# A change to a kernel

A Trainium2 kernel in raw Bass. Each change is traced through the code before it is run; then its result is given, and at the end why.

## The inputs

From the reference program:

~~~python
kernel_name = 'mk_decoder_preln_d1_seqx_r8_0a733c'
~~~

The reference program's inputs, by name, type and shape:

~~~text
x: float32 [32, 64, 512]
ctx_4096: float32 [32, 64, 512]
pos_BxS2: int32 [32, 64]
mask_BxSxS2_ik0: int32 [32, 64, 64]
L0_attn_w_q: float32 [512, 512]
L0_attn_w_k: float32 [512, 512]
L0_attn_w_v: float32 [512, 512]
L0_attn_w_o: float32 [512, 512]
L0_xattn_Wq: float32 [512, 4096]
L0_xattn_Wk: float32 [512, 1024]
L0_xattn_Wv: float32 [512, 1024]
L0_xattn_Wo: float32 [4096, 512]
L0_ffn_gate: float32 [8, 16]
L0_ffn_kernel: float32 [512, 512]
L0_ffn_bias: float32 [512]
L0_ffn_lora_A: float32 [16, 32, 512]
L0_ffn_lora_B: float32 [16, 512, 32]
L0_ffn_lora_A_shared: float32 [32, 512]
L0_ffn_lora_B_shared: float32 [512, 32]
~~~

## The kernel

This version passes the check below. Parts that the changes do not touch are left out, as marked.

~~~python
import numpy as np
import concourse.bass as bass
from concourse import mybir
F32 = mybir.dt.float32
F32R = mybir.dt.float32r
I32 = mybir.dt.int32
ALU = mybir.AluOpType
ACT = mybir.ActivationFunctionType
AX = mybir.AxisListType
P = 128
BATCH, SEQ, HIDDEN = 32, 64, 512
TOKENS = BATCH * SEQ
TILES = TOKENS // P
BLOCK = 512
NB = TOKENS // BLOCK
TPB = BLOCK // P
KC = HIDDEN // P
# ... lines 18 to 22 left out
H2, KVH, D2 = 32, 8, 128
# ... lines 24 to 31 left out
def need(engine, semaphore, value):
    if not isinstance(value, int) or value > 0:
        engine.wait_ge(semaphore, value)
# ... lines 35 to 38 left out
def product3(nc, out, chunks, before=lambda c: None):
# ... lines 40 to 60 left out
    def sb(self, name, shape, dt=F32):
        return self.stack.enter_context(self.nc.sbuf_tensor(self.prefix + name, shape, dt))
    def ps(self, name, shape=(P, 512)):
        return self.stack.enter_context(self.nc.psum_tensor(self.prefix + name, list(shape), F32))
    def sem(self, name):
        return self.stack.enter_context(self.nc.semaphore(self.prefix + name))
# ... lines 67 to 93 left out
def norm_and_values(nc, stack_type, norm1, xt_hi, xt_lo, v1, ident, wv_dram):
    with stack_type() as stack:
# ... lines 96 to 103 left out
        w_in, w_hi, w_ready = m.sem("w_in"), m.sem("w_hi"), m.sem("w_ready")
# ... lines 105 to 141 left out
        def _(dve):
# ... lines 143 to 147 left out
            def body(n, u):
# ... lines 149 to 152 left out
                nc.vector.tensor_tensor(t_lo[u][:, :, :], ps_t[u][:, :].rearrange("p (c n) -> p c n", c=KC),
                                        t_hi[u][:, :, :], ALU.subtract).then_inc(tile_lo, 1)
                if isinstance(n, int) and n == 0:
                    dve.wait_ge(w_hi, 1)
                    nc.vector.tensor_tensor(wv_lo[:, :, :], wv_raw[:, :, :], wv_hi[:, :, :], ALU.subtract).then_inc(w_ready, 1)
# ... lines 158 to 182 left out
def self_attention(nc, stack_type, x, norm2, xt_hi, xt_lo, v1, ident, wq_dram, wk_dram, wo_dram, heads_dram):
    with stack_type() as stack:
        m = Memory(nc, stack, "p3_")
        SCALE = 1.0 / float(np.sqrt(np.float32(D1)))
        ITS = G1 * NB
        UNITS, UB = 4, BLOCK // SEQ // 4
        UNITS_ALL = ITS * UNITS
        BB = BLOCK // SEQ
        raw = {w: m.sb(f"raw_{w}", [P, KC, P]) for w in "qk"}
        w_hi = {w: m.sb(f"w{w}_hi", [P, KC, P], F32R) for w in "qk"}
        w_lo = {w: m.sb(f"w{w}_lo", [P, KC, P], F32R) for w in "qk"}
# ... lines 194 to 211 left out
        raw_in = {w: m.sem(f"raw_in_{w}") for w in "qko"}
        part_hi = {w: m.sem(f"part_hi_{w}") for w in "qko"}
        ready = {w: m.sem(f"ready_{w}") for w in "qko"}
# ... lines 215 to 217 left out
        s_done, s_max, s_shifted = m.sem("s_done"), m.sem("s_max"), m.sem("s_shifted")
# ... lines 219 to 226 left out
        def _(sp):
            sp.dma_start(heads[:, :], heads_dram).then_inc(heads_in, 16)
            for g in range(G1):
                need(sp, ready["q"], g)
                sp.dma_start(raw["q"][:, :, :], wq_dram[:, :, g * P:(g + 1) * P]).then_inc(raw_in["q"], 16)
                need(sp, ready["k"], g)
                sp.dma_start(raw["k"][:, :, :], wk_dram[:, :, g * P:(g + 1) * P]).then_inc(raw_in["k"], 16)
                need(sp, ready["o"], g)
                sp.dma_start(wo_raw[:, :], wo_dram[g * P:(g + 1) * P, :]).then_inc(raw_in["o"], 16)
        def split_hi(act, w, g, after, count):
# ... lines 237 to 239 left out
            nc.scalar.activation(dst, src, ACT.Copy).then_inc(part_hi[w], 1)
        def split_lo(dve, w, g):
# ... lines 242 to 246 left out
            sub.then_inc(ready[w], 1)
        @block.tensor
        def _(pe):
# ... lines 250 to 255 left out
            def scores(n):
                it, u = n // UNITS, n % UNITS
                need(pe, q_spread, it + 1)
                need(pe, k_spread, it + 1)
                need(pe, s_shifted, n - 1)
                for r in range(UB):
                    b = u * UB + r
                    mm = nc.tensor.matmul(ps_s[n % 2][:, r * KSETS * SEQ:(r + 1) * KSETS * SEQ],
                                          q_x[it % 2][:, b, :, :].rearrange("p e q -> p (e q)"),
                                          k_x[it % 2][:, b, :, :].rearrange("p j k -> p (j k)"), start=True, stop=True)
                mm.then_inc(s_done, 1)
            def turn(n):
                need(pe, p_norm, n + 1)
                need(pe, pt_copied, n)
                for i in range(UB * KSETS // 2):
                    tr = nc.tensor.transpose(ps_p[:, i * P:(i + 1) * P], pn[n % 2][:, 2 * i:2 * i + 2, :].rearrange("p j k -> p (j k)"),
                                             ident[:, :])
                tr.then_inc(p_turned, 1)
            def mix(n):
                it, u = n // UNITS, n % UNITS
                need(pe, pt_copied, n + 1)
                if u == 0:
                    need(pe, v_ready, it + 1)
                    need(pe, out_lo, it)
                for r in range(UB):
                    b = u * UB + r
                    for c in range(HPG1 // 2):
                        half, e = c % (KSETS // 2), c // (KSETS // 2)
                        mm = nc.tensor.matmul(ps_o[c * 2 * D1:(c + 1) * 2 * D1, b * SEQ:(b + 1) * SEQ], v_x[it % 2][:, b, c, :],
                                              pt[n % 2][:, r * KSETS // 2 + half, e * SEQ:(e + 1) * SEQ], start=True, stop=True)
                mm.then_inc(pv_done, 1)
            def output(it, pair):
                need(pe, out_lo, it + 1)
                need(pe, ready["o"], group_of(it) + 1)
                need(pe, y_added, it * 2 + pair)
                for t in (2 * pair, 2 * pair + 1):
                    product3(nc, ps_y[:, t % 2, :], [(o_hi[:, t * P:(t + 1) * P], o_lo[:, t * P:(t + 1) * P],
                                                      wo_hi[:, :], wo_lo[:, :])]).then_inc(y_done, 1)
# ... lines 294 to 317 left out
        def _(act):
# ... lines 319 to 332 left out
            def exponentials(n):
                need(act, s_shifted, n + 1)
                need(act, p_norm, n - 1)
                nc.scalar.activation(p[n % 2][:, :, :], s[n % 2][:, :, :], ACT.Exp, scale=SCALE).then_inc(p_exp, 1)
            def copy_turned(n):
                need(act, p_turned, n + 1)
                need(act, pv_done, n - 1)
                nc.scalar.activation(pt[n % 2].rearrange("p i q -> p (i q)"), ps_p[:, :], ACT.Copy).then_inc(pt_copied, 1)
            def outputs_hi(it):
                need(act, pv_done, (it + 1) * UNITS)
                need(act, y_done, it * TPB)
                nc.scalar.activation(o_hi[:, :], ps_o[:, :], ACT.Copy).then_inc(out_hi, 1)
# ... lines 345 to 372 left out
        def _(dve):
            def shift(n):
                sc = ps_s[n % 2][:, :].rearrange("p (j k) -> p j k", k=SEQ)
                need(dve, s_done, n + 1)
                nc.vector.tensor_reduce(mx[n % 2][:, :], sc, AX.X, ALU.max).then_inc(s_max, 1)
                need(dve, s_max, n + 1)
                need(dve, p_exp, n - 1)
                nc.vector.tensor_tensor(s[n % 2][:, :, :], sc, mx[n % 2][:, :].unsqueeze(2).broadcast_to([P, UB * KSETS, SEQ]),
                                        ALU.subtract).then_inc(s_shifted, 1)
            def invert(n):
                need(dve, p_exp, n + 1)
                nc.vector.tensor_reduce(total[n % 2][:, :], p[n % 2][:, :, :], AX.X, ALU.add).then_inc(p_sum, 1)
                need(dve, p_sum, n + 1)
                need(dve, p_norm, n - 1)
                nc.vector.reciprocal(inv[n % 2][:, :], total[n % 2][:, :]).then_inc(p_inv, 1)
            def outputs_lo(it):
                need(dve, out_hi, it + 1)
                nc.vector.tensor_tensor(o_lo[:, :], ps_o[:, :], o_hi[:, :], ALU.subtract).then_inc(out_lo, 1)
# ... lines 391 to 399 left out
            def add(it, pair):
                first = block_of(it) * TPB + 2 * pair
                need(dve, y_done, it * TPB + 2 * pair + 2)
                need(dve, y_added, it * 2 + pair)
                xs = x[:, first:first + 2, :]
                nc.vector.tensor_tensor(xs, ps_y[:, :, :], xs, ALU.add).then_inc(y_added, 1)
                if group_of(it) == G1 - 1:
                    need(dve, y_added, it * 2 + pair + 1)
                    for t in range(2):
                        norm2.collect(nc, first + t)
# ... lines 410 to 441 left out
        def _(pool):
            def normalise_p(n):
                need(pool, p_inv, n + 1)
                need(pool, p_turned, n - 1)
                nc.gpsimd.tensor_tensor(pn[n % 2][:, :, :], p[n % 2][:, :, :], inv[n % 2][:, :].unsqueeze(2).broadcast_to([P, UB * KSETS, SEQ]),
                                        ALU.mult).then_inc(p_norm, 1)
# ... lines 448 to 455 left out
def keys_and_values(nc, stack_type, x, norm1, ident, x_dram, ident_dram, pos_dram, table_dram, ctx_dram, wk_dram, wv_dram,
                    k_scr, v_scr, cos_scr, sin_scr):
    with stack_type() as stack:
        m = Memory(nc, stack, "p1_")
        NKV = KVH * D2
# ... lines 461 to 464 left out
        raw = {w: m.sb(f"raw_{w}", [P, KC, NKV]) for w in "kv"}
        w_hi = {w: m.sb(f"w{w}_hi", [P, KC, NKV], F32R) for w in "kv"}
        w_lo = {w: m.sb(f"w{w}_lo", [P, KC, NKV], F32R) for w in "kv"}
        c_raw = [raw["k"][:, :, 0:BLOCK]] + [raw["v"][:, :, 0:BLOCK]] * (NB - 1)
        c_hi, c_lo = ([m.sb(f"c_{part}{i}", [P, KC, BLOCK], F32R) for i in range(2)] for part in ("hi", "lo"))
        ra, rb = m.sb("ra", [P, BLOCK]), m.sb("rb", [P, BLOCK])
# ... lines 471 to 482 left out
        part_hi, ready = {w: m.sem(f"part_hi_{w}") for w in "kv"}, {w: m.sem(f"ready_{w}") for w in "kv"}
# ... lines 484 to 492 left out
        def _(sp):
            for c in range(KC):
                sp.dma_start(c_raw[0][:, c, :], ctx_dram[:, c, 0:BLOCK]).then_inc(c_in0[c], 16)
                sp.dma_start(raw["v"][:, c, 0:BLOCK], wv_dram[:, c, 0:BLOCK]).then_inc(v_raw_in[c], 16)
            sp.dma_start(ident[:, :], ident_dram).then_inc(id_in, 16)
            for c in range(KC):
                sp.dma_start(raw["v"][:, c, BLOCK:NKV], wv_dram[:, c, BLOCK:NKV]).then_inc(v_raw_in[KC + c], 16)
            sp.wait_ge(c_ready, KC)
            for i in range(KVH):
                sp.dma_start(raw["k"][:, :, i * D2:(i + 1) * D2], wk_dram[:, :, i * D2:(i + 1) * D2]).then_inc(k_raw_in[i // 2], 16)
            def load_tokens(t):
                sp.dma_start(x[:, t, :], x_dram[:, t, :]).then_inc(x_in[t // KVH], 16)
            def store_tables(i):
                out, table = ((cos_scr, cos_t), (sin_scr, sin_t))[i % 2]
                cols = slice(i // 2 * BLOCK, (i // 2 + 1) * BLOCK)
                sp.dma_start(out[:, cols], table[:, cols]).then_inc(tables_out, 16)
# ... lines 509 to 511 left out
            def store_values(b, i):
                need(sp, v_copied, b * KVH + i + 1)
                t, g0 = i % TPB, (i // TPB) * (KVH // NH)
                sp.dma_start(v_scr[g0:g0 + KVH // NH, ds(b, 1), :, t, :].rearrange("g b p d -> p (g b) d"),
                             v_out[i % 2][:, :].rearrange("p (g d) -> p g d", d=D2)).then_inc(v_stored[i % 2], 16)
            def first():
# ... lines 518 to 524 left out
            def load_context(b):
                need(sp, c_ready, b * KC)
                sp.wait_ge(ready["v"], NH * KC)
                sp.dma_start(c_raw[b], ctx_dram[:, :, ds(b * BLOCK, BLOCK)]).then_inc(c_in, 16)
# ... lines 529 to 538 left out
            blocks(first, body)
# ... lines 540 to 544 left out
        def _(pool):
# ... lines 546 to 549 left out
            def body(b):
                for i in range(KVH):
# ... lines 552 to 554 left out
                    nc.gpsimd.tensor_tensor(k_out[i % 2][:, :], ra[:, :], rb[:, :], ALU.add).then_inc(k_added, 1)
            blocks(lambda: body(0), body)
        @block.scalar
        def _(act):
            def context_hi(b, c):
                nc.scalar.activation(c_hi[b % 2][:, c, :], c_raw[b][:, c, :], ACT.Copy).then_inc(c_part, 1)
            def value_weights_hi(n):
                h, c = n // KC, n % KC
                act.wait_ge(v_raw_in[n], 16)
                cols = slice(h * BLOCK, (h + 1) * BLOCK)
                nc.scalar.activation(w_hi["v"][:, c, cols], raw["v"][:, c, cols], ACT.Copy).then_inc(part_hi["v"], 1)
            def key_weights_hi(i):
                act.wait_ge(k_raw_in[i // 2], 32)
                cols = slice(i * D2, (i + 1) * D2)
                nc.scalar.activation(w_hi["k"][:, :, cols], raw["k"][:, :, cols], ACT.Copy).then_inc(part_hi["k"], 1)
            def copy_values(b, i):
                need(act, v_done, b * KVH + i + 1)
                need(act, v_stored[i % 2], (b * (KVH // 2) + i // 2) * 16)
                nc.scalar.activation(v_out[i % 2][:, :], ps_v[i % 2][:, :], ACT.Copy).then_inc(v_copied, 1)
            def first():
# ... lines 575 to 583 left out
                for n in range(2 * NB):
                    act.wait_ge(row_turned, n + 1)
                    dst = (cos_t, sin_t)[n % 2]
                    nc.scalar.activation(dst[:, (n // 2) * BLOCK:(n // 2 + 1) * BLOCK], ps_r[n % 2][:, :], ACT.Copy).then_inc(row_copied, 1)
# ... lines 588 to 599 left out
            blocks(first, body)
        @block.vector
        def _(dve):
            def context_lo(b, c):
                need(dve, c_part, b * KC + c + 1)
                nc.vector.tensor_tensor(c_lo[b % 2][:, c, :], c_raw[b][:, c, :], c_hi[b % 2][:, c, :], ALU.subtract).then_inc(c_ready, 1)
            def value_weights_lo(n):
                h, c = n // KC, n % KC
                dve.wait_ge(part_hi["v"], n + 1)
                cols = slice(h * BLOCK, (h + 1) * BLOCK)
                nc.vector.tensor_tensor(w_lo["v"][:, c, cols], raw["v"][:, c, cols], w_hi["v"][:, c, cols], ALU.subtract).then_inc(ready["v"], 1)
            def key_weights_lo(i):
                dve.wait_ge(part_hi["k"], i + 1)
                cols = slice(i * D2, (i + 1) * D2)
                nc.vector.tensor_tensor(w_lo["k"][:, :, cols], raw["k"][:, :, cols], w_hi["k"][:, :, cols], ALU.subtract).then_inc(ready["k"], 1)
            def rotate(b, i):
                n = b * KVH + i
                need(dve, k_done, n + 1)
                need(dve, k_added, n)
                rotate_terms(nc, ps_k[i % 2], cos_t[:, ds(b * BLOCK, BLOCK)], sin_t[:, ds(b * BLOCK, BLOCK)], ra, rb).then_inc(k_terms, 1)
            def first():
# ... lines 621 to 628 left out
                for i in range(KVH):
                    rotate(0, i)
                    if i < KC:
                        context_lo(1, i)
            def body(b):
                for i in range(KVH):
                    rotate(b, i)
# ... lines 636 to 642 left out
            blocks(first, body)
        @block.tensor
        def _(pe):
            def keys(b, i, before=lambda c: None):
                need(pe, k_terms, b * KVH + i - 1)
                cols = slice(i * D2, (i + 1) * D2)
                product3(nc, ps_k[i % 2][:, :], [(w_hi["k"][:, c, cols], w_lo["k"][:, c, cols], c_hi[b % 2][:, c, :], c_lo[b % 2][:, c, :])
                                                 for c in range(KC)], before).then_inc(k_done, 1)
            def values(b, i, before=lambda c: None):
                need(pe, v_copied, b * KVH + i - 1)
                t, h = i % TPB, i // TPB
                tile, cols = slice(t * P, (t + 1) * P), slice(h * BLOCK, (h + 1) * BLOCK)
                product3(nc, ps_v[i % 2][:, :], [(c_hi[b % 2][:, c, tile], c_lo[b % 2][:, c, tile], w_hi["v"][:, c, cols], w_lo["v"][:, c, cols])
                                                 for c in range(KC)], before).then_inc(v_done, 1)
            def weights_and_context(c):
                pe.wait_ge(c_ready, c + 1)
                pe.wait_ge(ready["v"], c + 1)
            def first():
                values(0, 0, weights_and_context)
                for i in range(1, KVH):
                    if i == TPB:
                        pe.wait_ge(ready["v"], NH * KC)
# ... lines 665 to 667 left out
                for n in range(2 * NB):
                    blk, part = n // 2, n % 2
                    need(pe, row_copied, n - 1)
                    for t in range(TPB):
                        tr = nc.tensor.transpose(ps_r[part][:, t * P:(t + 1) * P], rows[:, blk * TPB + t, part * D2:(part + 1) * D2], ident[:, :])
                    tr.then_inc(row_turned, 1)
                for i in range(KVH):
                    pe.wait_ge(ready["k"], i + 1)
# ... lines 676 to 680 left out
            blocks(first, body)
def cross_attention(nc, stack_type, x, norm2, norm3, xt_hi, xt_lo, cos_t, sin_t, bound, ident, mask_dram, cos_scr, sin_scr,
                    wq_dram, wo_dram, k_scr, v_scr):
    with stack_type() as stack:
        m = Memory(nc, stack, "p4_")
        SCALE = 1.0 / float(np.sqrt(np.float32(D2)))
        ITS, H = KVH * NB, HPG2
        PAIR, UT = 2, TPB // 2
# ... lines 689 to 701 stand in the diff
        xn = [pn[i].rearrange("p j k -> p (j k)") for i in range(2)]
        pt_hi, pt_lo = (m.sb(n, [P, UT, H * SEQ], F32R) for n in ("pt_hi", "pt_lo"))
        mx, total, inv = (m.sb(n, [P, SETS]) for n in ("mx", "total", "inv"))
        o_hi, o_lo = (m.sb(n, [P, UT, H, 2, SEQ], F32R) for n in ("o_hi", "o_lo"))
        ps_s, ps_p = m.ps("ps_s"), m.ps("ps_p")
        ps_q, ps_o, ps_y = ([m.ps(f"{n}{i}") for i in range(2)] for n in ("ps_q", "ps_o", "ps_y"))
# ... lines 708 to 715 stand in the diff
        p_exp, p_sum, p_inv, p_norm, p_turned = (m.sem(n) for n in ("p_exp", "p_sum", "p_inv", "p_norm", "p_turned"))
        pt_part, pt_ready = m.sem("pt_part"), m.sem("pt_ready")
        pv_done, out_hi, out_lo, y_done, y_added = (m.sem(n) for n in ("pv_done", "out_hi", "out_lo", "y_done", "y_added"))
        block = stack.enter_context(nc.Block())
        def tokens(it):
            return slice(it % NB * BLOCK, (it % NB + 1) * BLOCK)
        def output_of(n):
            return n // 2 // NB, n // 2 % NB * TPB + n % 2 * UT
# ... lines 724 to 735 stand in the diff
            sp.dma_start(sin_t[:, :], sin_scr).then_inc(tables_in, 16)
            load_q(0, 2)
# ... lines 738 to 770 stand in the diff
            def scores(n):
                if n >= HALVES:
                    return
                it, half = n // 2, n % 2
                need(pe, q_added, (it + 1) * H)
                need(pe, k_in, (it + 1) * 16)
                need(pe, s_bound, n)
                for j in range(UB):
                    cols = slice((half * UB + j) * SEQ, (half * UB + j + 1) * SEQ)
# ... lines 780 to 786 stand in the diff
                need(pe, pt_ready, n)
                for t in range(UT):
                    for pair in range(PAIR):
                        i = t * PAIR + pair
                        tr = nc.tensor.transpose(ps_p[:, i * P:(i + 1) * P],
                                                 pn[n % 2][:, pair * UB + 2 * t:pair * UB + 2 * t + 2, :].rearrange("p b k -> p (b k)"), ident[:, :])
                tr.then_inc(p_turned, 1)
            def mix(n):
                it, half = n // 2, n % 2
                need(pe, v_ready, it + 1)
                need(pe, pt_ready, n + 1)
                need(pe, out_lo, n)
                for t in range(UT):
                    tile = slice((half * UT + t) * P, (half * UT + t + 1) * P)
                    for i, (v, pt) in enumerate(((v_hi, pt_hi), (v_hi, pt_lo), (v_lo, pt_hi))):
                        for r in range(2):
                            rows = slice(r * SEQ, (r + 1) * SEQ)
                            mm = nc.tensor.matmul(ps_o[r][:, t * H * SEQ:(t + 1) * H * SEQ], v[rows, tile], pt[rows, t, :],
                                                  start=(i == 0), stop=(i == 2))
                mm.then_inc(pv_done, 1)
            def output(n, t):
# ... lines 808 to 816 stand in the diff
                    mm = nc.tensor.matmul(ps_y[t][:, :], ol, w_hi["o"][h][:, :], start=False, stop=(h == H - 1))
                mm.then_inc(y_done, 1)
            def turn_tile(t):
                need(pe, xn_ready, t + 1)
                need(pe, all_lo, t - 1)
                transpose_chunks(nc, ps_t[t % 2], xn[t % 2], ident).then_inc(transposed, 1)
            for t in range(TPB):
                turn_tile(t)
            need(pe, all_lo, TPB)
# ... lines 826 to 848 stand in the diff
        def _(act):
            def load_kv(it):
                if it >= ITS:
                    return
                g, b = it // NB, it % NB
                need(act, s_done, (it - 1) * 2)
                act.dma_start(k_t[it % 2][:, :], k_scr[g, b, :, :]).then_inc(k_in, 16)
                need(act, v_loaded, it * 16)
                need(act, v_ready, it)
                act.dma_start(v_in[:, :], v_scr[g, b, :, :, :].rearrange("p t d -> p (t d)")).then_inc(v_loaded, 16)
            def values_hi(it):
                need(act, v_loaded, (it + 1) * 16)
                need(act, pv_done, it * 2)
                nc.scalar.activation(v_hi[:, :], v_in[:, :], ACT.Copy).then_inc(v_part, 1)
            def exponentials(n):
                if n >= HALVES:
                    return
                need(act, s_shifted, n + 1)
                need(act, p_norm, n)
                nc.scalar.activation(p[:, :, :], s[:, :, :], ACT.Exp, scale=SCALE).then_inc(p_exp, 1)
            def turned_hi(n):
                need(act, p_turned, n + 1)
                need(act, pv_done, n)
                nc.scalar.activation(pt_hi.rearrange("p t q -> p (t q)"), ps_p[:, :], ACT.Copy).then_inc(pt_part, 1)
            def outputs_hi(n):
                if n < 0:
                    return
                need(act, pv_done, n + 1)
                need(act, y_done, n * UT)
                for r in range(2):
                    nc.scalar.activation(o_hi[:, :, :, r, :], ps_o[r][:, :].rearrange("p (t h q) -> p t h q", t=UT, h=H), ACT.Copy).then_inc(out_hi, 1)
            load_kv(0)
            norm2.finish_scalar(nc, act)
            for b, weights in enumerate(((0, 1), (), (2, 3), ())):
                for h in weights:
                    split_q_hi(act, 0, h)
                for t in range(b * TPB, (b + 1) * TPB):
# ... lines 886 to 913 stand in the diff
            def shift(n):
                if n >= HALVES:
                    return
                first = n // 2 % NB * (BLOCK // SEQ) + n % 2 * UB
                limits = bound[:, first:first + UB, :].rearrange("p b k -> p (b k)").unsqueeze(1).broadcast_to([P, PAIR, UB * SEQ])
                need(dve, s_done, n + 1)
# ... lines 920 to 925 left out
                nc.vector.tensor_tensor(s[:, :, :], s[:, :, :], mx[:, :].unsqueeze(2).broadcast_to([P, SETS, SEQ]),
                                        ALU.subtract).then_inc(s_shifted, 1)
            def invert(n):
                need(dve, p_exp, n + 1)
                nc.vector.tensor_reduce(total[:, :], p[:, :, :], AX.X, ALU.add).then_inc(p_sum, 1)
                need(dve, p_sum, n + 1)
                need(dve, p_norm, n)
                nc.vector.reciprocal(inv[:, :], total[:, :]).then_inc(p_inv, 1)
            def rotate(it, h):
                if it >= ITS:
                    return
                k = it * H + h
                need(dve, q_done, k + 1)
                need(dve, q_added, k)
                rotate_terms(nc, ps_q[h % 2], cos_t[:, tokens(it)], sin_t[:, tokens(it)], ra, rb).then_inc(q_terms, 1)
            def turned_lo(n):
                need(dve, pt_part, n + 1)
                nc.vector.tensor_tensor(pt_lo.rearrange("p t q -> p (t q)"), ps_p[:, :], pt_hi.rearrange("p t q -> p (t q)"),
                                        ALU.subtract).then_inc(pt_ready, 1)
            def outputs_lo(n):
                if n < 0:
                    return
                for r in range(2):
                    need(dve, out_hi, 2 * n + r + 1)
                    d = nc.vector.tensor_tensor(o_lo[:, :, :, r, :], ps_o[r][:, :].rearrange("p (t h q) -> p t h q", t=UT, h=H),
                                                o_hi[:, :, :, r, :], ALU.subtract)
                d.then_inc(out_lo, 1)
            def add(n, t):
                if n < 0:
                    return
                g, tile = output_of(n)
                need(dve, y_done, n * UT + t + 1)
                nc.vector.tensor_tensor(x[:, tile + t, :], ps_y[t][:, :], x[:, tile + t, :], ALU.add).then_inc(y_added, 1)
                if g == KVH - 1:
                    need(dve, y_added, n * UT + t + 1)
                    norm3.collect(nc, tile + t)
# ... lines 962 to 966 left out
            for b in range(NB):
                for t in range(b * TPB, (b + 1) * TPB):
# ... lines 969 to 971 left out
                    nc.vector.tensor_tensor(xt_lo[:, :, t * P:(t + 1) * P], ps_t[t % 2][:, :].rearrange("p (c n) -> p c n", c=KC),
                                            xt_hi[:, :, t * P:(t + 1) * P], ALU.subtract).then_inc(all_lo, 1)
                if b == 0:
                    dve.wait_ge(tables_in, 32)
                else:
                    rotate(0, b - 1)
                if b == 2:
                    dve.wait_ge(mask_in, 32)
                    nc.vector.tensor_scalar(bound[:, :, :], bound[:, :, :].bitcast(I32), 0, OPEN, ALU.not_equal, ALU.mult).then_inc(masked, 1)
# ... lines 981 to 1011 stand in the diff
        @block.gpsimd
        def _(pool):
            def normalise_p(n):
                need(pool, p_inv, n + 1)
                need(pool, p_turned, n - 1)
                nc.gpsimd.tensor_tensor(pn[n % 2][:, :, :], p[:, :, :], inv[:, :].unsqueeze(2).broadcast_to([P, SETS, SEQ]),
                                        ALU.mult).then_inc(p_norm, 1)
            def add_terms(it, h):
# ... lines 1020 to 1027 stand in the diff
            for w, h in (("q", 0), ("q", 1), ("q", 2), ("q", 3), ("add", 0), ("add", 1), ("add", 2), ("add", 3)):
                if w == "add":
# ... lines 1030 to 1051 stand in the diff
        GT = TILES // LB
        GTOK = GT * P
        gate, eye = m.sb("gate", [P, NCH, LB]), m.sb("eye", [P, RANK])
        pick = m.sb("pick", [P, NCH, LB, RANK])
        la, lb = m.sb("la", [P, NCH, HIDDEN]), m.sb("lb", [P, NCH, HIDDEN])
        a_all = m.sb("a_all", [P, KC, LB * RANK])
        as_raw = m.sb("as_raw", [P, KC, RANK])
        bs_raw = m.sb("bs_raw", [2 * RANK, HIDDEN])
        a_hi, a_lo = m.sb("a_hi", [P, KC, P], F32R), m.sb("a_lo", [P, KC, P], F32R)
        b_raw = m.sb("b_raw", [RANK, LB, HIDDEN])
        b_hi = [m.sb(f"b_hi{q}", [P, HIDDEN], F32R) for q in range(2)]
        b_lo = [m.sb(f"b_lo{q}", [P, HIDDEN], F32R) for q in range(2)]
        w_raw = m.sb("w_raw", [P, KC, HIDDEN])
        w_hi, w_lo = m.sb("w_hi", [P, KC, HIDDEN], F32R), m.sb("w_lo", [P, KC, HIDDEN], F32R)
        bias = m.sb("bias", [P, HIDDEN])
        xn = [m.sb(f"xn{u}", [P, HIDDEN]) for u in range(2)]
# ... lines 1068 to 1070 left out
        y = [m.sb(f"y{u}", [P, HIDDEN]) for u in range(2)]
        yb = [m.sb(f"yb{u}", [P, HIDDEN]) for u in range(2)]
# ... lines 1073 to 1095 left out
        def _(sp):
# ... lines 1097 to 1104 left out
            sp.dma_start(bias[:, :], bias_dram.broadcast_to([P, HIDDEN])).then_inc(loads["w"], 16)
# ... lines 1106 to 1114 left out
        def _(pool):
# ... lines 1116 to 1118 left out
            def body(n, q):
                for u in range(GT):
# ... lines 1121 to 1123 left out
                    nc.gpsimd.tensor_tensor(yb[u][:, :], y[u][:, :], bias[:, :], ALU.add).then_inc(y_biased, 1)
            groups(pool, body)
        @block.scalar
        def _(act):
            norm3.finish_scalar(nc, act)
            for c in range(KC):
                act.wait_ge(a_done, c + 1)
                nc.scalar.activation(a_all[:, c, :], ps_a[c % 2][:, 0:LB * RANK], ACT.Copy).then_inc(a_copied, 1)
            act.wait_ge(loads["w"], 32)
            nc.scalar.activation(w_hi[:, :, :], w_raw[:, :, :], ACT.Copy).then_inc(w_part, 1)
            act.wait_ge(zeroed, 6)
            act.wait_ge(loads["shared"], 32)
            nc.scalar.activation(a_hi[:, :, RANK:2 * RANK], as_raw[:, :, :], ACT.Copy).then_inc(shared_hi, 1)
            for q in range(2):
                nc.scalar.activation(b_hi[q][RANK:2 * RANK, :], bs_raw[RANK:2 * RANK, :], ACT.Copy).then_inc(shared_hi, 1)
            act.wait_ge(bm_done, 1)
            for b in range(NPC):
                nc.scalar.activation(b_raw[:, b, :], ps_y[0][b * RANK:(b + 1) * RANK, :], ACT.Copy).then_inc(b_copied, 1)
            def rank_parts(n):
                need(act, r_done, n + 1)
                need(act, y_done, n * GT)
                nc.scalar.activation(r_hi[:, :], ps_r[:, 0:GTOK], ACT.Copy).then_inc(rank_hi, 1)
            def body(n, q):
                for u in range(GT):
# ... lines 1148 to 1150 left out
                    nc.scalar.activation(t_hi[q][:, :, u * P:(u + 1) * P], ps_t[u][:, :].rearrange("p (c n) -> p c n", c=KC), ACT.Copy).then_inc(tile_hi, 1)
                need(act, r_done, n)
                nc.scalar.activation(a_hi[:, :, 0:RANK], a_all[:, :, ds(n * RANK, RANK)], ACT.Copy).then_inc(ag_hi, 1)
                need(act, y_done, (n - 1) * GT)
                nc.scalar.activation(b_hi[q][0:RANK, :].unsqueeze(1), b_raw[:, ds(n, 1), :], ACT.Copy).then_inc(bg_hi, 1)
# ... lines 1156 to 1162 left out
        def _(dve):
# ... lines 1164 to 1176 left out
            nc.vector.tensor_tensor(w_lo[:, :, :], w_raw[:, :, :], w_hi[:, :, :], ALU.subtract).then_inc(w_ready, 1)
            dve.wait_ge(zeroed, 6)
            dve.wait_ge(shared_hi, 3)
            nc.vector.tensor_tensor(a_lo[:, :, RANK:2 * RANK], as_raw[:, :, :], a_hi[:, :, RANK:2 * RANK], ALU.subtract).then_inc(shared_ready, 1)
            for q in range(2):
                nc.vector.tensor_tensor(b_lo[q][RANK:2 * RANK, :], bs_raw[RANK:2 * RANK, :], b_hi[q][RANK:2 * RANK, :],
                                        ALU.subtract).then_inc(shared_ready, 1)
# ... lines 1184 to 1186 left out
            def rank_parts(n):
                need(dve, rank_hi, n + 1)
                nc.vector.tensor_tensor(r_lo[:, :], ps_r[:, 0:GTOK], r_hi[:, :], ALU.subtract).then_inc(rank_lo, 1)
            def add(n):
                for u in range(GT):
                    t = n * GT + u
                    need(dve, y_done, t + 1)
                    need(dve, y_biased, t - 1)
                    nc.vector.tensor_tensor(y[u][:, :].unsqueeze(1), ps_y[u][:, :].unsqueeze(1), x[:, ds(t, 1), :], ALU.add).then_inc(y_added, 1)
            def body(n, q):
# ... lines 1197 to 1199 left out
                for u in range(GT):
                    t = n * GT + u
                    need(dve, tile_hi, t + 1)
                    nc.vector.tensor_tensor(t_lo[q][:, :, u * P:(u + 1) * P], ps_t[u][:, :].rearrange("p (c n) -> p c n", c=KC),
                                            t_hi[q][:, :, u * P:(u + 1) * P], ALU.subtract).then_inc(tile_lo, 1)
                need(dve, ag_hi, n + 1)
                nc.vector.tensor_tensor(a_lo[:, :, 0:RANK], a_all[:, :, ds(n * RANK, RANK)], a_hi[:, :, 0:RANK], ALU.subtract).then_inc(ag_ready, 1)
                need(dve, bg_hi, n + 1)
                nc.vector.tensor_tensor(b_lo[q][0:RANK, :].unsqueeze(1), b_raw[:, ds(n, 1), :], b_hi[q][0:RANK, :].unsqueeze(1),
                                        ALU.subtract).then_inc(bg_ready, 1)
                if exists(n - 1, LB):
                    rank_parts(n - 1)
                    add(n - 1)
            groups(dve, body)
            rank_parts(LB - 1)
            add(LB - 1)
        @block.tensor
        def _(pe):
# ... lines 1218 to 1243 left out
            def linear(n, q):
                for u in range(GT):
                    t, tile = n * GT + u, slice(u * P, (u + 1) * P)
                    need(pe, y_added, t - 1)
                    for c in range(KC):
                        nc.tensor.matmul(ps_y[u][:, :], t_hi[q][:, c, tile], w_hi[:, c, :], start=(c == 0), stop=False)
# ... lines 1250 to 1343 left out
~~~

## The check

Each version is built for the chip and then run in the instruction-level simulator with its race detector on. The run must end, and the outputs must be finite and agree with the reference within bounds. A version can fail by a data race, a semaphore race, a deadlock, NaN or inf, wrong values, a read of memory that it has not written, or a refusal by the build. The simulator fills memory that was never written with NaN and refuses most reads of bytes that still belong to an earlier tile.

## Change 1, to the kernel above

~~~diff
--- before.py
+++ after.py
@@ -689,13 +689,14 @@
         UB = UT * P // SEQ
         SETS = PAIR * UB
         HALVES = 2 * ITS
-        raw = {"q": [m.sb(f"raw_q{i}", [P, HIDDEN]) for i in range(2)], "o": [m.sb(f"raw_o{i}", [P, HIDDEN]) for i in range(H)]}
+        RING = H + 2
+        raw = [m.sb(f"raw{h}", [P, HIDDEN]) for h in range(H)]
         w_hi = {w: [m.sb(f"w{w}_hi{h}", [P, HIDDEN], F32R) for h in range(H)] for w in "qo"}
         w_lo = {w: [m.sb(f"w{w}_lo{h}", [P, HIDDEN], F32R) for h in range(H)] for w in "qo"}
         k_t = [m.sb(f"k_t{i}", [P, BLOCK]) for i in range(2)]
         v_in = m.sb("v_in", [P, BLOCK])
         v_hi, v_lo = m.sb("v_hi", [P, BLOCK], F32R), m.sb("v_lo", [P, BLOCK], F32R)
-        q_rot = m.sb("q_rot", [P, H, BLOCK])
+        q_rot = m.sb("q_rot", [P, RING, BLOCK])
         ra, rb = m.sb("ra", [P, BLOCK]), m.sb("rb", [P, BLOCK])
         s, p = m.sb("s", [P, SETS, SEQ]), m.sb("p", [P, SETS, SEQ])
         pn = [m.sb(f"pn{i}", [P, SETS, SEQ]) for i in range(2)]
@@ -708,8 +709,9 @@
         ps_t = ps_o
         mask_in, masked, tables_in = m.sem("mask_in"), m.sem("masked"), m.sem("tables_in")
         xn_ready, transposed, all_hi, all_lo = (m.sem(n) for n in ("xn_ready", "transposed", "all_hi", "all_lo"))
-        raw_in = {"q": [m.sem(f"raw_in_q{i}") for i in range(2)], "o": [m.sem(f"raw_in_o{i}") for i in range(H)]}
-        part_hi, ready = {w: m.sem(f"part_hi_{w}") for w in "qo"}, {w: m.sem(f"ready_{w}") for w in "qo"}
+        raw_in = [m.sem(f"raw_in{h}") for h in range(H)]
+        part_hi = {w: m.sem(f"part_hi_{w}") for w in "qo"}
+        q_ready, o_ready = m.sem("q_ready"), [m.sem(f"o_ready{h}") for h in range(H)]
         k_in, v_loaded, v_part, v_ready = (m.sem(n) for n in ("k_in", "v_loaded", "v_part", "v_ready"))
         q_done, q_terms, q_added = m.sem("q_done"), m.sem("q_terms"), m.sem("q_added")
         s_done, s_bound, s_max, s_shifted = m.sem("s_done"), m.sem("s_bound"), m.sem("s_max"), m.sem("s_shifted")
@@ -724,12 +726,12 @@
         @block.sync
         def _(sp):
             def load_q(g, h):
-                need(sp, ready["q"], 4 * g + h - 1)
-                sp.dma_start(raw["q"][h % 2][:, :].rearrange("p (c d) -> p c d", c=KC),
-                             wq_dram[:, :, (g * H + h) * D2:(g * H + h + 1) * D2]).then_inc(raw_in["q"][h % 2], 16)
+                need(sp, o_ready[h], g)
+                sp.dma_start(raw[h][:, :].rearrange("p (c d) -> p c d", c=KC),
+                             wq_dram[:, :, (g * H + h) * D2:(g * H + h + 1) * D2]).then_inc(raw_in[h], 16)
             def load_o(g, h):
-                need(sp, ready["o"], 4 * (g - 1) + h + 1)
-                sp.dma_start(raw["o"][h][:, :], wo_dram[(g * H + h) * D2:(g * H + h + 1) * D2, :]).then_inc(raw_in["o"][h], 16)
+                need(sp, q_ready, 4 * g + h + 1)
+                sp.dma_start(raw[h][:, :], wo_dram[(g * H + h) * D2:(g * H + h + 1) * D2, :]).then_inc(raw_in[h], 16)
             load_q(0, 0)
             load_q(0, 1)
             sp.dma_start(cos_t[:, :], cos_scr).then_inc(tables_in, 16)
@@ -738,33 +740,39 @@
             load_q(0, 3)
             for r in range(2):
                 sp.dma_start(bound[r * SEQ:(r + 1) * SEQ, :, :].bitcast(I32), mask_dram).then_inc(mask_in, 16)
-            for h in range(H):
-                load_o(0, h)
-            for g in range(1, KVH):
+            for g in range(KVH):
                 for h in range(H):
                     load_o(g, h)
-                for h in range(H):
-                    load_q(g, h)
+                if g + 1 < KVH:
+                    for h in range(H):
+                        load_q(g + 1, h)
         def split_q_hi(act, g, h):
-            need(act, raw_in["q"][h % 2], (2 * g + h // 2 + 1) * 16)
+            need(act, raw_in[h], (2 * g + 1) * 16)
             need(act, q_done, (g * NB - 1) * H + h + 1)
-            nc.scalar.activation(w_hi["q"][h][:, :], raw["q"][h % 2][:, :], ACT.Copy).then_inc(part_hi["q"], 1)
+            nc.scalar.activation(w_hi["q"][h][:, :], raw[h][:, :], ACT.Copy).then_inc(part_hi["q"], 1)
         def split_q_lo(pool, g, h):
             need(pool, part_hi["q"], 4 * g + h + 1)
-            nc.gpsimd.tensor_tensor(w_lo["q"][h][:, :], raw["q"][h % 2][:, :], w_hi["q"][h][:, :], ALU.subtract).then_inc(ready["q"], 1)
+            nc.gpsimd.tensor_tensor(w_lo["q"][h][:, :], raw[h][:, :], w_hi["q"][h][:, :], ALU.subtract).then_inc(q_ready, 1)
         def split_o_hi(act, g, h):
-            need(act, raw_in["o"][h], (g + 1) * 16)
+            need(act, raw_in[h], (2 * g + 2) * 16)
             need(act, y_done, g * NB * TPB)
-            nc.scalar.activation(w_hi["o"][h][:, :], raw["o"][h][:, :], ACT.Copy).then_inc(part_hi["o"], 1)
-        def split_o_lo(dve, g, h):
+            nc.scalar.activation(w_hi["o"][h][:, :], raw[h][:, :], ACT.Copy).then_inc(part_hi["o"], 1)
+        def split_o_lo_vector(dve, g, h):
             need(dve, part_hi["o"], 4 * g + h + 1)
-            nc.vector.tensor_tensor(w_lo["o"][h][:, :], raw["o"][h][:, :], w_hi["o"][h][:, :], ALU.subtract).then_inc(ready["o"], 1)
+            nc.vector.tensor_tensor(w_lo["o"][h][:, :], raw[h][:, :], w_hi["o"][h][:, :], ALU.subtract).then_inc(o_ready[h], 1)
+        def split_o_lo_pool(pool, g, h):
+            need(pool, part_hi["o"], 4 * g + h + 1)
+            nc.gpsimd.tensor_tensor(w_lo["o"][h][:, :], raw[h][:, :], w_hi["o"][h][:, :], ALU.subtract).then_inc(o_ready[h], 1)
+        def place(it, h):
+            return (it * H + h) % RING
+        def heads_ahead(n):
+            return [(n // 2 + 1, 2), (n // 2 + 1, 3)] if n % 2 == 0 else [(n // 2 + 2, 0), (n // 2 + 2, 1)]
         @block.tensor
         def _(pe):
             def queries(it, h, before=lambda c: None):
                 if it >= ITS:
                     return
-                need(pe, ready["q"], 4 * (it // NB) + h + 1)
+                need(pe, q_ready, 4 * (it // NB) + h + 1)
                 need(pe, q_terms, it * H + h - 1)
                 product3(nc, ps_q[h % 2][:, :], [(w_hi["q"][h][:, c * P:(c + 1) * P], w_lo["q"][h][:, c * P:(c + 1) * P],
                                                   xt_hi[:, c, tokens(it)], xt_lo[:, c, tokens(it)]) for c in range(KC)], before).then_inc(q_done, 1)
@@ -780,7 +788,7 @@
                     for h in range(H):
                         rows = slice(h % PAIR * SEQ, (h % PAIR + 1) * SEQ)
                         mm = nc.tensor.matmul(ps_s[rows, (h // PAIR * UB + j) * SEQ:(h // PAIR * UB + j + 1) * SEQ],
-                                              q_rot[:, h, cols], k_t[it % 2][:, cols], start=True, stop=True)
+                                              q_rot[:, place(it, h), cols], k_t[it % 2][:, cols], start=True, stop=True)
                 mm.then_inc(s_done, 1)
             def turn(n):
                 need(pe, p_norm, n + 1)
@@ -808,9 +816,9 @@
                 if n < 0:
                     return
                 need(pe, out_lo, n + 1)
-                need(pe, ready["o"], 4 * (n // 2 // NB) + H)
                 need(pe, y_added, n * UT + t - 1)
                 for h in range(H):
+                    need(pe, o_ready[h], n // 2 // NB + 1)
                     oh, ol = (o[:, t, h, :, :].rearrange("p r q -> p (r q)") for o in (o_hi, o_lo))
                     nc.tensor.matmul(ps_y[t][:, :], oh, w_hi["o"][h][:, :], start=(h == 0), stop=False)
                     nc.tensor.matmul(ps_y[t][:, :], oh, w_lo["o"][h][:, :], start=False, stop=False)
@@ -826,23 +834,19 @@
             for h in range(H):
                 queries(0, h, lambda c: turn_tile((h + 1) * TPB + c) if h + 1 < NB else None)
             need(pe, all_lo, TILES)
+            queries(1, 0)
+            queries(1, 1)
             scores(0)
-            for it in range(ITS):
-                n = 2 * it
-                queries(it + 1, 0)
+            for n in range(HALVES):
+                if n > 0:
+                    mix(n - 1)
+                turn(n)
                 scores(n + 1)
+                for it, h in heads_ahead(n):
+                    queries(it, h)
                 output(n - 1, 0)
-                queries(it + 1, 1)
-                turn(n)
                 output(n - 1, 1)
-                queries(it + 1, 2)
-                mix(n)
-                queries(it + 1, 3)
-                output(n, 0)
-                turn(n + 1)
-                output(n, 1)
-                scores(n + 2)
-                mix(n + 1)
+            mix(HALVES - 1)
             output(HALVES - 1, 0)
             output(HALVES - 1, 1)
         @block.scalar
@@ -886,28 +890,28 @@
                     need(act, transposed, t + 1)
                     nc.scalar.activation(xt_hi[:, :, t * P:(t + 1) * P], ps_t[t % 2][:, :].rearrange("p (c n) -> p c n", c=KC),
                                          ACT.Copy).then_inc(all_hi, 1)
+            exponentials(0)
             for h in range(H):
                 split_o_hi(act, 0, h)
-            for it in range(ITS):
-                n, g, b = 2 * it, it // NB, it % NB
+            load_kv(1)
+            for n in range(HALVES):
+                it, g, step = n // 2, n // (2 * NB), n % (2 * NB)
                 outputs_hi(n - 1)
-                exponentials(n)
-                values_hi(it)
-                if b == NB - 1 and g + 1 < KVH:
-                    split_q_hi(act, g + 1, 3)
-                load_kv(it + 1)
-                exponentials(n + 1)
                 turned_hi(n)
-                if b == 0 and g > 0:
+                if n % 2 == 0:
+                    values_hi(it)
+                if step == 1 and g > 0:
                     for h in range(H):
                         split_o_hi(act, g, h)
-                outputs_hi(n)
-                if b == NB - 2 and g + 1 < KVH:
+                if step == 4 and g + 1 < KVH:
                     split_q_hi(act, g + 1, 0)
                     split_q_hi(act, g + 1, 1)
-                turned_hi(n + 1)
-                if b == NB - 2 and g + 1 < KVH:
+                if step == 5 and g + 1 < KVH:
                     split_q_hi(act, g + 1, 2)
+                    split_q_hi(act, g + 1, 3)
+                if n % 2 == 1:
+                    load_kv(it + 2)
+                exponentials(n + 1)
             outputs_hi(HALVES - 1)
         @block.vector
         def _(dve):
@@ -981,31 +985,29 @@
                     dve.wait_ge(masked, 1)
                     nc.vector.tensor_scalar(bound[:, :, :], bound[:, :, :], MASKED, None, ALU.add).then_inc(masked, 1)
             rotate(0, H - 1)
-            for h in range(H):
-                split_o_lo(dve, 0, h)
             dve.wait_ge(masked, 2)
+            rotate(1, 0)
+            rotate(1, 1)
             shift(0)
-            for it in range(ITS):
-                n, g, b = 2 * it, it // NB, it % NB
+            for h in range(2):
+                split_o_lo_vector(dve, 0, h)
+            invert(0)
+            for n in range(HALVES):
+                g, step = n // (2 * NB), n % (2 * NB)
+                add(n - 2, 1)
                 outputs_lo(n - 1)
-                invert(n)
-                rotate(it + 1, 0)
+                turned_lo(n)
                 shift(n + 1)
+                if step == 1 and g > 0:
+                    for h in range(2):
+                        split_o_lo_vector(dve, g, h)
+                first, second = heads_ahead(n)
+                rotate(*first)
+                if n + 1 < HALVES:
+                    invert(n + 1)
+                rotate(*second)
                 add(n - 1, 0)
-                invert(n + 1)
-                rotate(it + 1, 1)
-                turned_lo(n)
-                add(n - 1, 1)
-                if b == 0 and g > 0:
-                    for h in range(H):
-                        split_o_lo(dve, g, h)
-                rotate(it + 1, 2)
-                outputs_lo(n)
-                rotate(it + 1, 3)
-                add(n, 0)
-                turned_lo(n + 1)
-                add(n, 1)
-                shift(n + 2)
+            add(HALVES - 2, 1)
             outputs_lo(HALVES - 1)
             for t in range(UT):
                 add(HALVES - 1, t)
@@ -1020,8 +1022,8 @@
                 if it >= ITS:
                     return
                 need(pool, q_terms, it * H + h + 1)
-                need(pool, s_done, it * 2)
-                nc.gpsimd.tensor_tensor(q_rot[:, h, :], ra[:, :], rb[:, :], ALU.add).then_inc(q_added, 1)
+                need(pool, s_done, 2 * ((it * H + h - RING) // H + 1))
+                nc.gpsimd.tensor_tensor(q_rot[:, place(it, h), :], ra[:, :], rb[:, :], ALU.add).then_inc(q_added, 1)
             def values_lo(it):
                 need(pool, v_part, it + 1)
                 nc.gpsimd.tensor_tensor(v_lo[:, :], v_in[:, :], v_hi[:, :], ALU.subtract).then_inc(v_ready, 1)
@@ -1030,22 +1032,29 @@
                     add_terms(0, h)
                 else:
                     split_q_lo(pool, 0, h)
-            for it in range(ITS):
-                n, g, b = 2 * it, it // NB, it % NB
-                normalise_p(n)
-                add_terms(it + 1, 0)
-                values_lo(it)
-                if b == NB - 1 and g + 1 < KVH:
+            add_terms(1, 0)
+            add_terms(1, 1)
+            for h in range(2, H):
+                split_o_lo_pool(pool, 0, h)
+            normalise_p(0)
+            for n in range(HALVES):
+                it, g, step = n // 2, n // (2 * NB), n % (2 * NB)
+                if n % 2 == 0:
+                    values_lo(it)
+                if step == 1 and g > 0:
+                    for h in range(2, H):
+                        split_o_lo_pool(pool, g, h)
+                if step == 4 and g + 1 < KVH:
+                    split_q_lo(pool, g + 1, 0)
+                    split_q_lo(pool, g + 1, 1)
+                if step == 5 and g + 1 < KVH:
+                    split_q_lo(pool, g + 1, 2)
                     split_q_lo(pool, g + 1, 3)
-                normalise_p(n + 1)
-                add_terms(it + 1, 1)
-                add_terms(it + 1, 2)
-                if b == NB - 2 and g + 1 < KVH:
-                    split_q_lo(pool, g + 1, 0)
-                add_terms(it + 1, 3)
-                if b == NB - 2 and g + 1 < KVH:
-                    split_q_lo(pool, g + 1, 1)
-                    split_q_lo(pool, g + 1, 2)
+                first, second = heads_ahead(n)
+                add_terms(*first)
+                if n + 1 < HALVES:
+                    normalise_p(n + 1)
+                add_terms(*second)
 def lora_linear(nc, stack_type, x, norm3, ident, gate_dram, eye_dram, la_dram, lb_dram, as_dram, bs_dram, w_dram, bias_dram, out_dram):
     with stack_type() as stack:
         m = Memory(nc, stack, "p5_")
~~~

### Trace

1. The hunks, in order.
   - Allocation: `raw` becomes four tiles shared by q and o, `RING = H + 2` is added, and `q_rot` grows to RING planes.
   - Semaphores: `raw_in[h]`, `q_ready` and `o_ready[h]` replace the dictionaries.
   - Sync: `load_q` and `load_o` alternate on `raw[h]` with new waits.
   - Splits: new counts, with the o low parts divided between vector and pool. `place` and `heads_ahead` are new.
   - PE: `scores` reads the ring, `output` waits per head, and the main loop runs over halves with two heads ahead.
   - Scalar: `exponentials(0)` and `load_kv(1)` come before the loop, and `load_kv(it + 2)` sits in odd halves.
   - Vector and pool: loops reordered, and `add_terms` waits on a ring count.

2. Constants. `load_q` used `4 * g + h`, and the scalar preamble splits heads 0 to 3, so H = 4. NB = 4, TPB = 4, UT = 2, UB = 4, SETS = 8, ITS = 32, HALVES = 64, RING = 6.

3. Space. `raw` goes from six tiles of 2048 bytes per partition to four, a saving of 4096. `q_rot` gains two planes of 2048, an addition of 4096. The net change is 0. Semaphores in this group go from 6+2+2 = 10 to 4+2+1+4 = 11, one more. The Trainium skill's overview gives 256 semaphores per core, and one more is a small change.

4. Can a load overwrite `raw[h]` while a split reads it? `load_o(0,2)` waits `q_ready >= 3`, which the pool raises after `split_q_lo(0,2)`. That split itself waited on `part_hi["q"] >= 3`, so both readers are finished. `load_q(1,2)` waits `o_ready[2] >= 1`, raised after the o low split, which followed the o high split. For g = 7 `load_o(7,3)` waits 32, the last q split. Both directions close.

5. Could `raw_in[h]` be met by the wrong load? The q load of group g brings it to (2g+1)*16 and the o load to (2g+2)*16. Each load is issued only after the previous one was consumed, so a single DMA is in flight per semaphore. The waits match: 16, 32, 48 for g = 0, 0, 1.

6. Are the ring slots released correctly? Head k = it*4+h uses slot k%6, whose last tenant is k-6, belonging to iteration (k-6)//4. The wait is twice that plus 2. For k = 0 the value is -2 and for k = 4 it is 0, so both are skipped. For k = 6 it is 2, met by `scores(1)`, which PE issues before `queries(1,2)` at n = 0. For k = 36 it is 16, the end of iteration 7, which owns head 30. The reader uses the same `place`. This closes.

7. Do the q weights survive long enough? `heads_ahead(n)` gives heads 2n+6 and 2n+7. For group 0 the last iteration, it = 3, has heads 0,1 at n = 3 and heads 2,3 at n = 4. `split_q_hi(1,0)` at step 4 waits `q_done >= 13`, and `split_q_hi(1,2)` at step 5 waits 15, both met by those issues. The new weights are first used at n = 5 and wait `q_ready >= 5`. The o weights at n = 9 wait `y_done >= 16`, which `output(7,1)` at PE n = 8 gives.

8. Operands of the new pool split: `raw[h]`, `w_hi["o"][h]` and `w_lo["o"][h]` are all SBUF tensors of [P, 512], so the rule that GpSimd has no PSUM access is not touched.

9. Scalar queue. The old loop ran `values_hi(it)` and then `load_kv(it + 1)`. The new one runs `load_kv(0)`, the preamble, `exponentials(0)`, four `split_o_hi(0,h)`, then `load_kv(1)`, and only in loop trip n = 0 `values_hi(0)`. `v_in` is still one tile and `load_kv` is not changed.

10. Run `load_kv(1)` by hand:
   - `need(act, s_done, (it - 1) * 2)` is 0 and is skipped.
   - The DMA into `k_t[1]` is issued.
   - `need(act, v_loaded, it * 16)` is 16, met by the load of `v_in` in `load_kv(0)`.
   - `need(act, v_ready, it)` is `v_ready >= 1`.

11. Who brings `v_ready` to 1? Its only printed increment is in the pool's `values_lo`, at `.then_inc(v_ready, 1)`. `values_lo(0)` first waits `need(pool, v_part, it + 1)`, that is `v_part >= 1`. `v_part` is incremented only by `values_hi`, on the scalar engine. The first such call is `values_hi(0)` in trip n = 0, behind the `load_kv(1)` that is waiting.

12. Could the scalar queue pass the wait? The engines have one instruction stream each, and the Trainium skill's PSUM page states that ScalarE, VectorE and GpSimdE queues are strict FIFO. `act.wait_ge` stands in the stream ahead of `values_hi(0)`. The cycle is scalar `v_ready >= 1`, pool `v_part >= 1`, scalar `values_hi(0)`. No timing opens it.

13. Later trips have the same form. At n = 1, `load_kv(2)` would ask `v_ready >= 2`, needing `values_hi(1)` from n = 2. At n = 61, it = 30, `load_kv(32)` returns early, while n = 59 with `load_kv(31)` would ask for 31 against `values_hi(30)` at n = 60. The K load tolerates two ahead through `k_t[it % 2]`, but V does not.

14. What else happens before the stall? `exponentials(0)` needs `s_shifted >= 1`. PE issues `scores(0)` after `queries(1,1)`, vector runs `rotate(1,0)`, `rotate(1,1)`, `shift(0)`, and pool runs the matching `add_terms`, so it completes. Split o waits 32 on `raw_in[h]`, supplied after `q_ready`. PE then passes `turn(0)` and waits at `output(0,0)` or `mix(0)` for later signals, and vector stops at `turned_lo(0)` on `pt_part >= 1`, since `turned_hi(0)` is behind the same scalar wait.

15. Weighing. The shared `raw` tiles, the ring and the weight reuse close on their counts, and no race or unwritten read shows in the printed lines. The wait in `load_kv(1)` is certain on every schedule and comes before the first loop trip of this phase. The forecast is a deadlock with the scalar engine at `v_ready >= 1`.

Verdict before the run: it deadlocks (chance of passing: 3 in 100).

### Result

The version deadlocked.

~~~text
DeadlockException: Deadlock detected!
simulate(): machine quiescent with 7 timeline(s) still parked — deadlock:
  Core 0: ACT waits for PL, PL waits for ACT.
  The program has branches, so an instruction said to be still to come may never run.
  Core 0: ACT is stuck at I-12888 (DMACopy, kernel.py:862): p4_v_ready (Sem205) is 0 and must be >= 1. PL I-16167 (TensorTensor, kernel.py:1029) would add 1, but PL is stuck at it; 31 more instructions would add to it.
  Core 0: PL is stuck at I-16167 (TensorTensor, kernel.py:1029): p4_v_part (Sem204) is 0 and must be >= 1. ACT I-12892 (Activation, kernel.py:866) would add 1, but comes 2 instructions after I-12888, where ACT is stuck; 31 more instructions would add to it.
  Core 0: SP is stuck at I-5979 (DMACopy, kernel.py:734): p4_q_ready (Sem197) is 4 and must be >= 5. PL I-16208 (TensorTensor, kernel.py:755) would add 1, but comes 26 instructions after I-16167, where PL is stuck; 27 more instructions would add to it.
  Core 0: DVE is stuck at I-14073 (TensorTensor, kernel.py:947): p4_pt_part (Sem218) is 0 and must be >= 1. ACT I-12890 (Activation, kernel.py:876) would add 1, but comes 1 instruction after I-12888, where ACT is stuck; 63 more instructions would add to it.
  Core 0: PE is stuck at I-6333 (EventSemaphore, just before kernel.py:812): p4_v_ready (Sem205) is 0 and must be >= 1. PL I-16167 (TensorTensor, kernel.py:1029) would add 1, but PL is stuck at it; 31 more instructions would add to it.
~~~

## Trying a fix

Steps 10 to 13 found it: ACT at line 862 needs p4_v_ready (0, wants 1), PL at 1029 needs p4_v_part (0, wants 1), whose increment stands two instructions behind ACT's wait. Both `load_kv(1)` and `load_kv(it + 2)` must follow the previous iteration's `values_hi`.

~~~diff
--- before.py
+++ after.py
@@ -894,5 +894,4 @@
             for h in range(H):
                 split_o_hi(act, 0, h)
-            load_kv(1)
             for n in range(HALVES):
                 it, g, step = n // 2, n // (2 * NB), n % (2 * NB)
@@ -910,6 +909,6 @@
                     split_q_hi(act, g + 1, 2)
                     split_q_hi(act, g + 1, 3)
-                if n % 2 == 1:
-                    load_kv(it + 2)
+                if n % 2 == 0:
+                    load_kv(it + 1)
                 exponentials(n + 1)
             outputs_hi(HALVES - 1)
~~~

Each `load_kv(it + 1)` now follows `values_hi(it)`, so the pool can reach `v_ready >= it + 1`. Its K arrives one trip before `scores(2 * it + 2)`, and `exponentials(2 * it)` before it proves the previous K load landed, so `k_in` counts stay ordered. Space and counts are unchanged. The reordered loops close when traced in steady state and at both ends; an ordering fault hidden behind left-out lines is the remaining risk. Chance of passing: 88 in 100.

The patched version passed the check.

The run confirms that the order of the scalar stream was the fault, under the simulator (the patched version was not run on a chip). The patch cures it, keeps every wait, and gives up the longer K lookahead. Neither hunk was tested alone. In the forecast, "Its K arrives one trip before" claims too much: the DMA is issued one trip before, and `scores` still waits on `k_in`. The hidden ordering fault that it feared did not show.

## Why change 1 failed

A wait cannot be met by work that stands later on the same engine's stream, even when the chain runs through another engine. The rule comes from the code and the message. Before the change `values_hi(it)` stood ahead of `load_kv(it + 1)`, so the wait that protects the single tile `v_in` could always be met.

A chip would hang too (not run): the waits are in the program, and the Trainium skill's page on debugging hangs names unsatisfiable semaphore waits as a cause.

The trace in hindsight. The forecast of a deadlock was right, by the right cause. Steps 10 and 11 decided it. Step 14 leaves one place open that the code settles: PE "waits at `output(0,0)` or `mix(0)`". In trip n = 1 `mix(n - 1)` comes first, so PE stops inside `mix(0)`, as the message shows. Step 13 says "The K load tolerates two ahead through `k_t[it % 2]`". That holds for the buffers only: `load_kv(it + 2)` before `exponentials(2 * it + 2)` could put two K loads in flight on `k_in`, with the later increment ordered after neither the wait for the earlier load nor that load's own increments. Step 15, which sees no race in the printed lines, passes over this hazard. The deadlock came first, so no run shows it, and the patched version issues each K load after the previous one landed. It keeps the shared `raw` tiles and the ring, so the closings of steps 4 to 7 stand under the check.

To carry over. When a load is moved earlier on an engine's stream, trace the increment its wait needs back through the other engines, and check that no link of that chain stands later on the same stream. A second buffer for one operand (`k_t`) does not cover a single-buffered one (`v_in`) loaded by the same helper.
